# Attention schedule: per-head building of the layer-0 position-bias table, earlier or later placement of its logarithms, and shifted slots for the output scaling and projection

A Trainium2 kernel in raw Bass, reviewed for correctness before it was run.

## The reference

~~~python
import numpy as np
import jax
import jax.numpy as jnp
def _softmax(x, axis=-1):
    return jax.nn.softmax(x, axis=axis)
def _gelu(x):
    return jax.nn.gelu(x, approximate=True)
def _silu(x):
    return jax.nn.silu(x)
def _sigmoid(x):
    return jax.nn.sigmoid(x)
def _layernorm(x, axis=-1, eps=1e-05):
    m = jnp.mean(x, axis=axis, keepdims=True)
    v = jnp.var(x, axis=axis, keepdims=True)
    return (x - m) / jnp.sqrt(v + eps)
def _scatter_add(tgt, idx, src, axis=0):
    return tgt.at[idx].add(src)
def _segment_sum(src, seg, n):
    return jax.ops.segment_sum(src, seg, n)
kernel_name = 'mk_macaron_d2_jaxref_r8_62f761'
def setup_inputs(seed: int=0):
    np.random.seed(seed)
    _w = jnp.asarray
    def _L0_attn_setup():
        import jax, jax.numpy as jnp
        import numpy as np
        B, S, D_MODEL, H, D = (2, 256, 128, 16, 64)
        SCALE = 1.0 / float(np.sqrt(D))
        def _rope(t, c, s):
            d2 = t.shape[-1] // 2
            t1, t2 = (t[..., :d2], t[..., d2:])
            return jnp.concatenate([t1 * c - t2 * s, t1 * s + t2 * c], axis=-1)
        key = jax.random.key(seed)
        ks = jax.random.split(key, 5)
        x = jax.random.normal(ks[0], (B, S, D_MODEL), jnp.float32)
        qkv_w = jax.random.normal(ks[1], (3 * H * D, D_MODEL), jnp.float32) * 0.02
        out_w = jax.random.normal(ks[2], (D_MODEL, H * D), jnp.float32) * 0.02
        bias_p = jax.random.uniform(ks[3], (H, 1, 1), jnp.float32) * 2.0
        bias_a = jax.random.uniform(ks[4], (H, 1, 1), jnp.float32)
        rope_freqs = 10000.0 ** (-jnp.arange(D // 2, dtype=jnp.float32) / (D // 2))
        return {'x': x, 'qkv_w': qkv_w, 'out_w': out_w, 'bias_p': bias_p, 'bias_a': bias_a, 'rope_freqs': rope_freqs}
    _L0_attn_in = _L0_attn_setup()
    def _L0_ffn_setup():
        import jax, jax.numpy as jnp
        import numpy as np
        B, S, D, E, H, K = (64, 256, 128, 32, 512, 8)
        key = jax.random.key(seed)
        k0, k1, k2, k3 = jax.random.split(key, 4)
        x = jax.random.normal(k0, (B, S, D), jnp.float32)
        gate_w = jax.random.normal(k1, (E, D), jnp.float32) * (1.0 / np.sqrt(D))
        gate_b = jnp.zeros((E,), jnp.float32)
        w1 = jax.random.normal(k2, (E, D + 1, H), jnp.float32) * (1.0 / np.sqrt(D + 1))
        w2 = jax.random.normal(k3, (E, H + 1, D), jnp.float32) * (1.0 / np.sqrt(H + 1))
        return {'x': x, 'gate_w': gate_w, 'gate_b': gate_b, 'w1': w1, 'w2': w2}
    _L0_ffn_in = _L0_ffn_setup()
    def _L1_attn_setup():
        import math
        import jax, jax.numpy as jnp
        import numpy as np
        NUM_HEAD = 16
        BLOCK_SIZE = 256
        def get_slopes(n):
            def pow2(n):
                start = 2 ** (-2 ** (-(math.log2(n) - 3)))
                return [start * start ** i for i in range(n)]
            if math.log2(n).is_integer():
                return pow2(n)
            c = 2 ** math.floor(math.log2(n))
            return pow2(c) + get_slopes(2 * c)[0::2][:n - c]
        key = jax.random.key(seed)
        ks = jax.random.split(key, 5)
        B, T, C = (4, 256, 128)
        x = jax.random.normal(ks[0], (B, T, C), dtype=jnp.float32)
        Wq = 0.02 * jax.random.normal(ks[1], (C, C), dtype=jnp.float32)
        Wk = 0.02 * jax.random.normal(ks[2], (C, C), dtype=jnp.float32)
        Wv = 0.02 * jax.random.normal(ks[3], (C, C), dtype=jnp.float32)
        Wo = 0.02 * jax.random.normal(ks[4], (C, C), dtype=jnp.float32)
        return {'x': x, 'Wq': Wq, 'Wk': Wk, 'Wv': Wv, 'Wo': Wo}
    _L1_attn_in = _L1_attn_setup()
    def _L1_ffn_setup():
        import jax, jax.numpy as jnp
        import numpy as np
        BLOCK = 16
        _GRID = jnp.array([0.0, 0.5, 1.0, 1.5, 2.0, 3.0, 4.0, 6.0], dtype=jnp.float32)
        _MID = jnp.array([0.25, 0.75, 1.25, 1.75, 2.5, 3.5, 5.0], dtype=jnp.float32)
        def fp4_quant_dequant(x):
            shape = x.shape
            xb = x.reshape(shape[:-1] + (shape[-1] // BLOCK, BLOCK))
            scale = jnp.max(jnp.abs(xb), axis=-1, keepdims=True) / 6.0
            scale = jnp.maximum(scale, jnp.float32(1e-12))
            xn = xb / scale
            idx = jnp.searchsorted(_MID, jnp.abs(xn))
            q = _GRID[idx] * jnp.sign(xn) * scale
            return q.reshape(shape)
        def fp4_linear(x, w):
            xq = fp4_quant_dequant(x)
            wq = fp4_quant_dequant(w)
            return jnp.einsum('bsk,nk->bsn', xq, wq)
        key = jax.random.key(seed)
        k1, k2, k3, k4 = jax.random.split(key, 4)
        H, I = (128, 352)
        x = jax.random.normal(k1, (4, 512, H), dtype=jnp.float32)
        w_gate = jax.random.normal(k2, (I, H), dtype=jnp.float32) * 0.02
        w_up = jax.random.normal(k3, (I, H), dtype=jnp.float32) * 0.02
        w_down = jax.random.normal(k4, (H, I), dtype=jnp.float32) * 0.02
        return {'x': x, 'w_gate': w_gate, 'w_up': w_up, 'w_down': w_down}
    _L1_ffn_in = _L1_ffn_setup()
    _d = {'L0_attn_x': _L0_attn_in['x'], 'L0_attn_qkv_w': _L0_attn_in['qkv_w'], 'L0_attn_out_w': _L0_attn_in['out_w'], 'L0_attn_bias_p': _L0_attn_in['bias_p'], 'L0_attn_bias_a': _L0_attn_in['bias_a'], 'L0_attn_rope_freqs': _L0_attn_in['rope_freqs'], 'L0_ffn_gate_w': _L0_ffn_in['gate_w'], 'L0_ffn_gate_b': _L0_ffn_in['gate_b'], 'L0_ffn_w1': _L0_ffn_in['w1'], 'L0_ffn_w2': _L0_ffn_in['w2'], 'L1_attn_Wq': _L1_attn_in['Wq'], 'L1_attn_Wk': _L1_attn_in['Wk'], 'L1_attn_Wv': _L1_attn_in['Wv'], 'L1_attn_Wo': _L1_attn_in['Wo'], 'L1_ffn_w_gate': _L1_ffn_in['w_gate'], 'L1_ffn_w_up': _L1_ffn_in['w_up'], 'L1_ffn_w_down': _L1_ffn_in['w_down']}
    _x0 = _d['L0_attn_x']
    _d['L0_attn_x'] = jax.random.normal(jax.random.fold_in(jax.random.key(seed), 1), (4, 512, 128), dtype=_x0.dtype)
    del _x0
    return _d
def reference(L0_attn_x, L0_attn_qkv_w, L0_attn_out_w, L0_attn_bias_p, L0_attn_bias_a, L0_attn_rope_freqs, L0_ffn_gate_w, L0_ffn_gate_b, L0_ffn_w1, L0_ffn_w2, L1_attn_Wq, L1_attn_Wk, L1_attn_Wv, L1_attn_Wo, L1_ffn_w_gate, L1_ffn_w_up, L1_ffn_w_down):
    def _L0_attn_ref(x, qkv_w, out_w, bias_p, bias_a, rope_freqs):
        import jax, jax.numpy as jnp
        import numpy as np
        B, S, D_MODEL, H, D = (2, 256, 128, 16, 64)
        SCALE = 1.0 / float(np.sqrt(D))
        def _rope(t, c, s):
            d2 = t.shape[-1] // 2
            t1, t2 = (t[..., :d2], t[..., d2:])
            return jnp.concatenate([t1 * c - t2 * s, t1 * s + t2 * c], axis=-1)
        Bb, Ss, _ = x.shape
        qkv = (x @ qkv_w.T).reshape(Bb, Ss, 3, H, D)
        q = qkv[:, :, 0].transpose(0, 2, 1, 3)
        k = qkv[:, :, 1].transpose(0, 2, 1, 3)
        v = qkv[:, :, 2].transpose(0, 2, 1, 3)
        pos = jnp.arange(Ss, dtype=jnp.float32)
        ang = pos[:, None] * rope_freqs[None, :]
        c = jnp.cos(ang)[None, None]
        s = jnp.sin(ang)[None, None]
        q = _rope(q, c, s)
        k = _rope(k, c, s)
        scores = jnp.einsum('bhqd,bhkd->bhqk', q, k) * SCALE
        p = jnp.maximum(bias_p, 0.01)
        a = jnp.maximum(bias_a, 0.01)
        dist = jnp.abs(pos[None, :] - pos[:, None])
        kb = -p * jnp.log1p(a * dist)
        attn = jax.nn.softmax(scores + kb[None], axis=-1)
        out = jnp.einsum('bhqk,bhkd->bhqd', attn, v)
        out = out.transpose(0, 2, 1, 3).reshape(Bb, Ss, H * D)
        return out @ out_w.T
    def _L0_ffn_ref(x, gate_w, gate_b, w1, w2):
        import jax, jax.numpy as jnp
        import numpy as np
        B, S, D, E, H, K = (64, 256, 128, 32, 512, 8)
        b, s, d = x.shape
        logits = jnp.einsum('bsd,ed->bse', x, gate_w) + gate_b
        probs = jax.nn.softmax(logits, axis=-2)
        vals_t, idx_t = jax.lax.top_k(probs.transpose(0, 2, 1), K)
        vals = vals_t.transpose(0, 2, 1)
        idx = idx_t.transpose(0, 2, 1)
        flat_idx = idx.reshape(b, K * E)
        tok = jnp.take_along_axis(x, flat_idx[:, :, None], axis=1)
        tok = tok.reshape(b, K, E, d)
        merged = jnp.einsum('bked,bke->bed', tok, vals)
        ones = jnp.ones(merged.shape[:-1] + (1,), merged.dtype)
        h = jnp.einsum('bei,eih->beh', jnp.concatenate([merged, ones], -1), w1)
        h = jax.nn.gelu(h, approximate=False)
        o = jnp.einsum('bej,ejo->beo', jnp.concatenate([h, ones], -1), w2)
        out_tok = jnp.einsum('beo,bke->bkeo', o, vals).reshape(b, K * E, d)
        out = jnp.zeros_like(x).at[jnp.arange(b)[:, None], flat_idx].add(out_tok)
        return out
    def _L1_attn_ref(x, Wq, Wk, Wv, Wo):
        import math
        import jax, jax.numpy as jnp
        import numpy as np
        NUM_HEAD = 16
        BLOCK_SIZE = 256
        def get_slopes(n):
            def pow2(n):
                start = 2 ** (-2 ** (-(math.log2(n) - 3)))
                return [start * start ** i for i in range(n)]
            if math.log2(n).is_integer():
                return pow2(n)
            c = 2 ** math.floor(math.log2(n))
            return pow2(c) + get_slopes(2 * c)[0::2][:n - c]
        B, T, C = x.shape
        nh, hd = (NUM_HEAD, C // NUM_HEAD)
        q = (x @ Wq).reshape(B, T, nh, hd).transpose(0, 2, 1, 3)
        k = (x @ Wk).reshape(B, T, nh, hd).transpose(0, 2, 1, 3)
        v = (x @ Wv).reshape(B, T, nh, hd).transpose(0, 2, 1, 3)
        attn = jnp.einsum('bhqd,bhkd->bhqk', q, k) / jnp.sqrt(jnp.float32(hd))
        slopes = jnp.asarray(get_slopes(nh), dtype=jnp.float32)
        bias = slopes[:, None] * (jnp.arange(T, dtype=jnp.float32) - (BLOCK_SIZE - 1))
        attn = attn + bias[None, :, None, :]
        causal = jnp.tril(jnp.ones((T, T), dtype=bool))
        masked = jnp.where(causal[None, None], attn.astype(jnp.float32), jnp.finfo(jnp.float32).min)
        probs = jax.nn.softmax(masked, axis=-1)
        out = jnp.einsum('bhqk,bhkd->bhqd', probs, v)
        out = out.transpose(0, 2, 1, 3).reshape(B, T, C)
        return out @ Wo
    def _L1_ffn_ref(x, w_gate, w_up, w_down):
        import jax, jax.numpy as jnp
        import numpy as np
        BLOCK = 16
        _GRID = jnp.array([0.0, 0.5, 1.0, 1.5, 2.0, 3.0, 4.0, 6.0], dtype=jnp.float32)
        _MID = jnp.array([0.25, 0.75, 1.25, 1.75, 2.5, 3.5, 5.0], dtype=jnp.float32)
        def fp4_quant_dequant(x):
            shape = x.shape
            xb = x.reshape(shape[:-1] + (shape[-1] // BLOCK, BLOCK))
            scale = jnp.max(jnp.abs(xb), axis=-1, keepdims=True) / 6.0
            scale = jnp.maximum(scale, jnp.float32(1e-12))
            xn = xb / scale
            idx = jnp.searchsorted(_MID, jnp.abs(xn))
            q = _GRID[idx] * jnp.sign(xn) * scale
            return q.reshape(shape)
        def fp4_linear(x, w):
            xq = fp4_quant_dequant(x)
            wq = fp4_quant_dequant(w)
            return jnp.einsum('bsk,nk->bsn', xq, wq)
        gate = fp4_linear(x, w_gate)
        y = fp4_linear(x, w_up)
        h = jax.nn.silu(gate) * y
        return fp4_linear(h, w_down)
    x = L0_attn_x
    x = x + 0.5 * _L0_ffn_ref(_layernorm(x, axis=-1), L0_ffn_gate_w, L0_ffn_gate_b, L0_ffn_w1, L0_ffn_w2)
    x = x + _L0_attn_ref(_layernorm(x, axis=-1), L0_attn_qkv_w, L0_attn_out_w, L0_attn_bias_p, L0_attn_bias_a, L0_attn_rope_freqs)
    x = x + 0.5 * _L0_ffn_ref(_layernorm(x, axis=-1), L0_ffn_gate_w, L0_ffn_gate_b, L0_ffn_w1, L0_ffn_w2)
    x = x + 0.5 * _L1_ffn_ref(_layernorm(x, axis=-1), L1_ffn_w_gate, L1_ffn_w_up, L1_ffn_w_down)
    x = x + _L1_attn_ref(_layernorm(x, axis=-1), L1_attn_Wq, L1_attn_Wk, L1_attn_Wv, L1_attn_Wo)
    x = x + 0.5 * _L1_ffn_ref(_layernorm(x, axis=-1), L1_ffn_w_gate, L1_ffn_w_up, L1_ffn_w_down)
    return x
_drawn_inputs = setup_inputs
def setup_inputs(seed=0):
    import zlib
    import numpy as np
    out = dict(_drawn_inputs(seed))
    spreads = {'L0_ffn_gate_b': (0.0, 0.8)}
    factors = {'L0_attn_bias_p': 3.154,
     'L0_attn_bias_a': 3.725,
     'L0_attn_rope_freqs': 8.0,
     'L1_attn_Wq': 8.0,
     'L1_attn_Wk': 8.0,
     'L1_attn_Wv': 3.895,
     'L1_attn_Wo': 3.862,
     'L1_ffn_w_gate': 5.546,
     'L1_ffn_w_up': 5.285,
     'L1_ffn_w_down': 5.301}
    for name, (base, spread) in spreads.items():
        noise = np.random.default_rng([zlib.crc32(name.encode()), seed]).standard_normal(out[name].shape)
        drawn = base * np.exp(spread * noise) if base else spread * noise
        out[name] = jnp.asarray(drawn.astype(out[name].dtype))
    for name, factor in factors.items():
        out[name] = (out[name] * factor).astype(out[name].dtype)
    return out
~~~

## The kernel before

This version passed the check below.

Parts that the change does not touch are left out, as marked.

~~~python
import math
from contextlib import ExitStack
import numpy as np
import concourse.bass as bass
from concourse import mybir
F32 = mybir.dt.float32
I32 = mybir.dt.int32
F32R = mybir.dt.float32r
ALU = mybir.AluOpType
ACT = mybir.ActivationFunctionType
AX = mybir.AxisListType
P = 128
B, S, D = 4, 512, 128
NT = B * S // P
TB = S // P
E, H1 = 32, 512
NG, EG = 8, 4
NC1 = H1 // P
LN_EPS = 1e-5
I4, BLK = 352, 16
I4P = 384
GR = 88
BIG = 3.0e38
SLOPES = [2.0 ** (-0.5 * (h + 1)) for h in range(16)]
def at(e, sem, value):
    if isinstance(value, int) and value <= 0:
        return
    e.wait_ge(sem, value)
# ... lines 29 to 35 left out
def build(nc, a, out):
    ctx = ExitStack()
    with ctx:
        def sb(name, shape, dt=F32):
            return ctx.enter_context(nc.sbuf_tensor(name, shape, dt))
        def sem(name):
            return ctx.enter_context(nc.semaphore(name))
# ... lines 43 to 56 left out
        CT = gat[:, 2, :].rearrange("p (t m) -> p t m", t=TB)
# ... lines 58 to 68 left out
        pcol = sb("pcol", [P, 16])
        pa = sb("pa", [P, 4])
        qkscale = sb("qkscale", [P, 2])
        hmask = sb("hmask", [P, 16])
# ... lines 73 to 84 left out
        PS = ctx.enter_context(nc.psum_tensor("PS", [P, 8, 512], F32))
        phase1, phase2 = ExitStack(), ExitStack()
        def own(stack, name, shape, dt=F32):
            return stack.enter_context(nc.sbuf_tensor(name, shape, dt))
# ... lines 89 to 95 left out
        PT0 = own(phase2, "PT0", [P, 2, 2, 4, S])
        T0 = own(phase2, "T0", [P, 2, 896])
        LNB = own(phase2, "LNB", [P, 2, 896])
        kcs = own(phase2, "kcs", [P, 2, S])
# ... lines 100 to 103 left out
        SS = xflat[:, 0:2 * S].rearrange("p (r s) -> p r s", r=2)
        RB = xflat[:, 2 * S:3 * S].rearrange("p (t m) -> p t m", t=4)
        V0 = gat[:, 0, :].rearrange("p (k m) -> p k m", k=4)
        COSP = (xflat[:, 3 * S:4 * S], kcs[:, 0, :])
        SINP = (gat[:, 3, :], kcs[:, 1, :])
        HIGH = (scr[:, 5, :], gat[:, 1, :])
        OT = gat[:, 2, :]
        PP = scr[:, 0:4, :]
        RS = scr[:, 4, :]
# ... lines 113 to 158 left out
        LATE = (B - 1,)
# ... lines 160 to 172 left out
        def ln_batch(e, b):
            for t in range(TB * b, TB * b + TB):
                e.tensor_scalar(xn[:, t, :], x[:, t, :], mv[:, t, 0:1], rstd[:, t:t + 1], ALU.subtract, ALU.mult).then_inc(s_xn, 1)
        def ln_act(e, l):
            e.wait_ge(s_ln, l + 1)
# ... lines 178 to 187 left out
        def moe_pe(e, r, l):
# ... lines 189 to 246 left out
            for t in range(TB):
                e.matmul(PS[:, t, :], prob[:, t * P:(t + 1) * P], oM, start=True, stop=True).then_inc(s_y0, 1)
        def moe_act(e, r, l, after_ct=None):
            ln_act(e, l)
            for c in range(B):
# ... lines 252 to 258 left out
            for g in range(NG):
                e.wait_ge(s_h, NG * r + g + 1)
                at(e, s_htp, NG * r + g - 1)
                e.activation(hsb[:, g % 2, :], PS[:, g % 2, :], ACT.Gelu).then_inc(s_hg, 1)
        def moe_dve(e, ch, r, l, after_c=None):
            ln_scale(e, ch, l, range(B) if l == 0 else LATE)
            for b in range(B):
# ... lines 266 to 268 left out
            e.wait_ge(s_lg, r + 1)
            ch(e.tensor_scalar(prob, PS[:, 4, :], gb[:, 0:1], None, ALU.add))
            e.tensor_reduce(col[:, 0:1], prob, AX.X, ALU.max, negate=True).then_inc(s_nm, 1)
            e.wait_ge(s_ex, r + 1)
            ch(e.reciprocal(col[:, 2:3], col[:, 1:2]))
            ch(e.tensor_scalar(prob, prob, col[:, 2:3], None, ALU.mult))
            ch(e.max(top[:, :], prob))
            ch(e.match_replace(rest, top[:, :], prob, 0.0))
# ... lines 277 to 299 left out
            for t in range(TB):
                e.wait_ge(s_y0, TB * r + t + 1)
                e.scalar_tensor_tensor(xv[:, t, :, :], PS[:, t, :].rearrange("p (b d) -> p b d", b=B), 0.5,
                                       xv[:, t, :, :], ALU.mult, ALU.add)
        MAGIC = 1.5 * 2.0 ** 22
        def quant_scale(e, ch, src, sc, ri):
            ch(e.tensor_reduce(sc, src, AX.X, ALU.max, apply_absolute_value=True))
            ch(e.tensor_scalar(sc, sc, 1.0 / 6.0, 1e-12, ALU.mult, ALU.max))
            ch(e.reciprocal(ri, sc))
        def quant_magic(e, ch, src, ri, xs, ex, m):
            ch(e.scalar_tensor_tensor(xs, src, 1.0 - 2.0 ** -22, ri, ALU.mult, ALU.mult))
            ch(e.tensor_scalar(ex, xs.bitcast(I32), 0x7F800000, None, ALU.bitwise_and))
            return e.tensor_scalar(m, ex.bitcast(F32), 1.0, MAGIC, ALU.max, ALU.mult)
        def bc(sc, nb):
            return sc.unsqueeze(2).broadcast_to([sc.shape[0], nb, BLK])
        def blocks(v):
            return v.rearrange("p (n k) -> p n k", k=BLK)
        def quant_weight(e, ch, w, rows, nb):
# ... lines 318 to 323 left out
            ch(e.tensor_tensor(xs, xs, m, ALU.subtract))
            e.tensor_tensor(blocks(w), blocks(xs), bc(sc, nb), ALU.mult).then_inc(s_wq, 1)
        q8_xs, q8_m = scr[:, 0, :], scr[:, 1, :]
        q8_e = scr[:, 2, :]
# ... lines 328 to 331 left out
        NH = NT // 2
        ORDER = [("x", 0), ("x", 1), ("x", 2), ("h", 0), ("x", 3), ("h", 1)] + [("h", p) for p in range(2, NH)]
        NQ = len(ORDER)
# ... lines 335 to 398 left out
        def fp4_act(e, r, l):
# ... lines 400 to 407 left out
            def h_t(p):
                e.wait_ge(s_tph, NH * r + p + 1)
                at(e, s_dn, NH * r + p - 1)
                e.activation(f_hT[:, p % 2, :, :, :].rearrange("p k c m -> p k (c m)"), PS[:, 6:8, 0:I4P], ACT.Copy)\
                    .then_inc(s_hqT, 1)
            fp4_steps(xt, silu, h_t, lambda p: None)
        def fp4_dve(e, ch, r, l):
            ch(e.memset(f_hq[:, :, :, I4:I4P], 0.0))
            ln_scale(e, ch, l, range(B) if l == 3 else LATE)
            def quant(m):
                src, dst, (xs, ex, mm), (sc, ri) = q_operands(m)
                nb = sc.shape[-1]
                at(e, s_q2, NQ * r + m - 1)
                quant_scale(e, ch, src, sc, ri)
                quant_magic(e, ch, src, bc(ri, nb), blocks(xs), blocks(ex.bitcast(I32)), blocks(mm)).then_inc(s_q1, 1)
            def add(q):
                e.wait_ge(s_dn, NH * r + 2 * (q + 1))
                xv = x[:, TB * q:TB * q + TB, :].rearrange("p t d -> p (t d)")
                e.scalar_tensor_tensor(xv, PS[:, 1 - q % 2, :], 0.5, xv, ALU.mult, ALU.add).then_inc(s_fa, 1)
                if q not in LATE and l < 5:
                    e.wait_ge(s_fa, B * r + q + 1)
                    ln_stats(e, q)
            ln_batch(e, 0)
            ln_batch(e, 1)
            for m, (kind, k) in enumerate(ORDER):
                if kind == "x":
                    e.wait_ge(s_xn, NT * l + TB * (k + 1))
                    quant(m)
                    if k + 2 < B:
                        ln_batch(e, k + 2)
                else:
                    e.wait_ge(s_sg, NH * r + k + 1)
                    e.tensor_tensor(f_h[:, k % 2, :, :], f_sg[:, k % 2, :, :], PS[:, 4:6, 0:I4], ALU.mult).then_inc(s_hm, 1)
                    e.wait_ge(s_hm, NH * r + k + 1)
                    quant(m)
                    if k >= 4 and k % 2 == 0:
                        add(k // 2 - 2)
            add(B - 2)
            add(B - 1)
        def fp4_pool(e, ch, r):
            for m, (kind, k) in enumerate(ORDER):
                src, dst, (xs, ex, mm), (sc, ri) = q_operands(m)
                nb = sc.shape[-1]
                e.wait_ge(s_q1, NQ * r + m + 1)
                if kind == "h" and k >= 2:
                    e.wait_ge(s_tph, NH * r + k - 1)
                ch(e.tensor_tensor(xs, xs, mm, ALU.add))
                ch(e.tensor_tensor(xs, xs, mm, ALU.subtract))
                xb, scb = blocks(xs), bc(sc, nb)
                if kind == "h":
                    xb = xb.rearrange("p (t n) k -> p t n k", t=2)
                    scb = sc.rearrange("p (t n) -> p t n", t=2).unsqueeze(3).broadcast_to([P, 2, nb // 2, BLK])
                e.tensor_tensor(dst, xb, scb, ALU.mult).then_inc(s_q2, 1)
        BOTH = ("scores_in_psum", "scores_ready", "exp_ready", "recip_ready", "recip_spread", "probsT_in_psum",
                "probsT_ready", "rsum_in_psum", "rsum_ready", "v_ready", "out_in_psum", "outT_ready", "y_in_psum", "y_added")
        ONLY = (("q_in_psum", "k_in_psum", "v_in_psum", "q_rotated", "k_rotated", "q_ready", "k_ready", "q_high", "k_high",
                 "q_low", "k_low", "q_stacked", "k_stacked", "table_ready", "log_ready", "slopes_picked",
                 "qk_weights_loaded", "v_weights_loaded"),
                ("proj_in_psum", "v_in_psum", "all_v_ready", "high_ready", "low_ready", "q_masked"))
        QK = ("q", "k")
        STACKED = (4 * 16, 8 * 16)
        s_st1 = [sem(f"a1_stacks{r}_loaded") for r in range(2)]
        names = {(w, n): sem(f"a{w}_{n}") for w in (0, 1) for n in BOTH + ONLY[w]}
        def att_params(w):
            HB = 2 if w == 0 else 4
            width = (lambda qt: S) if w == 0 else (lambda qt: P * (qt + 1))
            return HB, 4 * HB, width, (8 if w == 0 else 4)
        PV_AT, RSUMS_AT, RSUMS_COPY_AT = ((3, 4, 5, 6), (3, 5, 7, 9)), (5, 10), (6, 11)
        OUT_AT, OUT_LAG, Y_AT, Y_LAG, ADD_AT = (0, 12), (2, 1), (1, 14), (2, 1), (3, 15)
        S_BANKS = ((0, 1, 0, 1, 0, 1, 0, 1), (0, 1, 4, 5) * 4)
        T_LAG, EVAC_LAG = 1, 2
        def bank_last(w, u):
            banks = S_BANKS[w]
            return next(d for d in range(1, len(banks) + 1) if banks[(u - d) % len(banks)] == banks[u])
        def g_(w, n):
            return names[(w, n)]
        PT = (PT0, PT1)
        def att_pe(e, w):
            HB, NU, width, NI = att_params(w)
            def scores(n, b, u):
                U = n * NU + u
                at(e, g_(w, "scores_ready"), U - bank_last(w, u) + 1)
                if u == 0:
                    if w == 0:
                        for k in range(2):
                            e.wait_ge(g_(0, QK[k] + "_stacked"), (n + 1) * STACKED[k])
                    else:
                        e.wait_ge(g_(1, "q_masked"), (n + 1) * 4)
                h, qt = u // 4, u % 4
                q0 = qt * P
                if w == 0:
                    lhs = QS0[:, b % 2, h, q0:q0 + P]
                    e.matmul(PS[:, S_BANKS[0][u], :], lhs, KH0[:, b % 2, h, :], start=True, stop=False)
                    last = e.matmul(PS[:, S_BANKS[0][u], :], lhs, KL0[:, b % 2, h, :], start=False, stop=True)
                else:
                    wd_ = max(width(qt), 2 * P)
                    last = e.matmul(PS[:, S_BANKS[1][u], 0:wd_], QP1[:, b % 2, h, q0:q0 + P], K4[:, b % 2, 0:wd_],
                                    start=True, stop=True)
                last.then_inc(g_(w, "scores_in_psum"), 1)
            def proj(n, b, k):
                if k == 0:
                    at(e, g_(0, "v_ready"), n - 2)
                at(e, g_(0, QK[k] + "_rotated"), n)
                if b == 0:
                    e.wait_ge(g_(0, "qk_weights_loaded"), n * 4 + 16)
                e.matmul(PS[:, 4 + k, :], wqkv[:, k, :], xT[:, b * S:(b + 1) * S], start=True, stop=True)\
                    .then_inc(g_(0, QK[k] + "_in_psum"), 1)
            def v_proj(n, b, q_before):
                if b == 0:
                    e.wait_ge(g_(0, "v_weights_loaded"), n * 4 + 16)
                e.wait_ge(g_(0, "q_rotated"), q_before + 1)
                for t in range(TB):
                    last = e.matmul(PS[:, 4, t * P:(t + 1) * P], xT[:, b * S + t * P:b * S + (t + 1) * P],
                                    wqkv[:, 2, :], start=True, stop=True, skip_group_check=True)
                last.then_inc(g_(0, "v_in_psum"), 1)
            def probs_t(n, u):
                U = n * NU + u
                e.wait_ge(g_(w, "exp_ready"), U + 1)
                at(e, g_(w, "probsT_ready"), U - 1)
                nk = width(u % 4) // P
                for k in range(nk):
                    last = e.transpose(PS[:, 2 + u % 2, k * P:(k + 1) * P], PP[:, u % 4, k * P:(k + 1) * P], ident[:, :])
                last.then_inc(g_(w, "probsT_in_psum"), 1)
            def pv(n, b, k):
                if k == 0:
                    e.wait_ge(g_(w, "probsT_ready"), (n + 1) * NU)
                    e.wait_ge(g_(w, "v_ready"), n + 1)
                    at(e, g_(w, "outT_ready"), n)
                M = P // HB
# ... lines 537 to 559 left out
            def body(i):
                for b in range(B):
                    n = i * B + b
                    first = isinstance(i, int) and n == 0
                    last_block = isinstance(i, int) and n == B * NI - 1
                    for u in range(NU):
                        if u + 2 < NU:
                            scores(n, b, u + 2)
                        elif not last_block:
                            scores(n + 1, (b + 1) % B, u + 2 - NU)
                        if w == 0:
                            ahead = not (isinstance(i, int) and n + 2 >= B * NI)
                            if u in (0, 2) and ahead:
                                proj(n + 2, (b + 2) % B, 1 if u == 0 else 0)
                            if u == 7:
                                v_proj(n, b, n + 2 if ahead else B * NI - 1)
                        if not first:
                            if u in PV_AT[w]:
                                pv(n - 1, (b - 1) % B, PV_AT[w].index(u))
                            if u == RSUMS_AT[w]:
                                rsums(n - 1)
                        if u == Y_AT[w] and not (isinstance(i, int) and n < Y_LAG[w]):
                            y(n - Y_LAG[w], i if b >= Y_LAG[w] else i - 1, (b - Y_LAG[w]) % B)
                        if u >= T_LAG:
                            probs_t(n, u - T_LAG)
                        elif not first:
                            probs_t(n - 1, NU + u - T_LAG)
            if w == 0:
                for c in range(2):
# ... lines 589 to 610 left out
                xt_pe(e, 4, 0)
                e.wait_ge(s_ld1, 16 * 7)
                for b in range(B):
                    if b + 1 < B:
                        xt_pe(e, 4, b + 1)
                    qk(b)
                    v(b)
                e.wait_ge(g_(1, "low_ready"), 2 * B)
                e.wait_ge(g_(1, "all_v_ready"), B)
            scores(0, 0, 0)
            scores(0, 0, 1)
            body(0)
            with e.Fori(1, NI - 1) as i:
                body(i)
            body(NI - 1)
            for u in range(NU - T_LAG, NU):
                probs_t(B * NI - 1, u)
            if Y_LAG[w] == 2:
                y(B * NI - 2, NI - 1, B - 2)
            for k in range(4):
                pv(B * NI - 1, B - 1, k)
            rsums(B * NI - 1)
            y(B * NI - 1, NI - 1, B - 1)
        def att_act(e, w):
            HB, NU, width, NI = att_params(w)
            def exps(n, u):
                U = n * NU + u
                e.wait_ge(g_(w, "scores_ready"), U + 1)
                at(e, g_(w, "probsT_in_psum"), U - 3)
                wd_ = width(u % 4)
                e.activation(PP[:, u % 4, 0:wd_], SS[:, u % 2, 0:wd_], ACT.Exp, bias=nmax[:, u % 4:u % 4 + 1],
                             scale=-1.0, accum_out=sums[:, u % 4:u % 4 + 1]).then_inc(g_(w, "exp_ready"), 1)
            def evac(n, b, u):
                U = n * NU + u
                e.wait_ge(g_(w, "probsT_in_psum"), U + 1)
                if u < 2:
                    at(e, g_(w, "out_in_psum"), n - 1)
                h, qt = u // 4, u % 4
                nk = width(qt) // P
                e.activation(PT[w][:, b % 2, h, 0:nk, qt * P:(qt + 1) * P],
                             PS[:, 2 + u % 2, 0:nk * P].rearrange("p (k m) -> p k m", k=nk), ACT.Copy)\
                    .then_inc(g_(w, "probsT_ready"), 1)
            def rsums(n):
                e.wait_ge(g_(w, "rsum_in_psum"), n + 1)
                at(e, g_(w, "outT_ready"), n)
                e.activation(RS, PS[:, 7, :], ACT.Copy).then_inc(g_(w, "rsum_ready"), 1)
            def v_copy(n):
                at(e, g_(0, "out_in_psum"), n)
                e.wait_ge(g_(0, "v_in_psum"), n + 1)
                e.activation(V0[:, :, :].rearrange("p k m -> p (k m)"), PS[:, 4, :], ACT.Copy).then_inc(g_(0, "v_ready"), 1)
            def high(n, k):
                e.wait_ge(g_(0, QK[k] + "_ready"), n + 1)
                at(e, g_(0, QK[k] + "_stacked"), n * STACKED[k])
                if k == 1:
                    at(e, g_(0, "scores_in_psum"), (n - 1) * NU)
                e.activation(HIGH[k].bitcast(F32R), COSP[k], ACT.Copy).then_inc(g_(0, QK[k] + "_high"), 1)
            def logs(i):
                e.wait_ge(g_(w, "slopes_picked"), i + 1)
                at(e, g_(w, "table_ready"), i)
                for h in range(2):
                    e.activation(LNB[:, h, :], dist[:, :], ACT.Ln, bias=1.0, scale=pa[:, h:h + 1]).then_inc(g_(w, "log_ready"), 1)
            def body(i):
                for b in range(B):
                    n = i * B + b
                    first = isinstance(i, int) and n == 0
                    last_block = isinstance(i, int) and n == B * NI - 1
                    for u in range(NU):
                        exps(n, u)
                        if u >= EVAC_LAG:
                            evac(n, b, u - EVAC_LAG)
                        elif not first:
                            evac(n - 1, b - 1, NU + u - EVAC_LAG)
                        if u == RSUMS_COPY_AT[w] and not first:
                            rsums(n - 1)
                        if w == 0:
                            if u == 0 and not first:
                                v_copy(n - 1)
                            if u in (5, 7) and not (isinstance(i, int) and n + 2 >= B * NI):
                                high(n + 2, 1 if u == 5 else 0)
                            if b == 1 and u == 3 and not (isinstance(i, int) and i == NI - 1):
                                logs(i + 1)
            if w == 0:
                for c in range(B):
                    xt_act(e, 1, c)
                for n in range(2):
                    for k in (1, 0):
                        high(n, k)
                    if n == 0:
                        logs(0)
            else:
                xt_act(e, 4, 0)
                for b in range(B):
                    if b + 1 < B:
                        xt_act(e, 4, b + 1)
                    for k in range(2):
                        e.wait_ge(g_(1, "proj_in_psum"), 2 * b + k + 1)
                        e.activation(QK1[:, k, 0, b * S:(b + 1) * S].bitcast(F32R), PS[:, 4 + 2 * (b % 2) + k, :], ACT.Copy,
                                     scale=qkscale[:, k:k + 1]).then_inc(g_(1, "high_ready"), 1)
                    e.wait_ge(g_(1, "v_in_psum"), b + 1)
                    e.activation(V1[:, TB * b:TB * b + TB, :].rearrange("p t m -> p (t m)"), PS[:, 2 + b % 2, :], ACT.Copy)\
                        .then_inc(g_(1, "all_v_ready"), 1)
            body(0)
            with e.Fori(1, NI - 1) as i:
                body(i)
            body(NI - 1)
            n = B * NI - 1
            for u in range(NU - EVAC_LAG, NU):
                evac(n, B - 1, u)
            if w == 0:
                v_copy(n)
            rsums(n)
        def att_dve(e, ch, w):
            HB, NU, width, NI = att_params(w)
            def add_max(n, b, u):
                h, qt = u // 4, u % 4
                wd_ = width(qt)
                u0 = 384 - P * qt
                if w == 0:
                    bias, scale = T0[:, h, u0:u0 + wd_], -0.125
                else:
                    bias, scale = D1[:, u0:u0 + wd_], -SLOPES[4 * b + h]
                e.tensor_tensor_reduce(SS[:, u % 2, 0:wd_], PS[:, S_BANKS[w][u], 0:wd_], bias,
                                       scale=scale, scalar=BIG, op0=ALU.add, op1=ALU.min,
                                       accum_out=nmax[:, u % 4:u % 4 + 1]).then_inc(g_(w, "scores_ready"), 1)
            def step(n, b, u, first):
                U = n * NU + u
                e.wait_ge(g_(w, "scores_in_psum"), U + 1)
                if not (first and u < 2):
                    e.wait_ge(g_(w, "exp_ready"), U - 1)
                    recip(n, u - 2, b) if u >= 2 else recip(n - 1, NU + u - 2, b - 1)
                add_max(n, b, u)
            def recip(n, u, b):
                e.reciprocal(rsum[:, b % 2, u:u + 1], sums[:, u % 4:u % 4 + 1]).then_inc(g_(w, "recip_ready"), 1)
            def out_t(n):
                e.wait_ge(g_(w, "out_in_psum"), n + 1)
                e.wait_ge(g_(w, "rsum_ready"), n + 1)
                at(e, g_(w, "y_in_psum"), n)
                e.tensor_tensor(OT, PS[:, 6, :], RS, ALU.mult).then_inc(g_(w, "outT_ready"), 1)
            def rope(n, k, part):
                if part == 0:
                    e.wait_ge(g_(0, QK[k] + "_in_psum"), n + 1)
                    at(e, g_(0, QK[k] + "_low"), n)
                    e.tensor_tensor(COSP[k], PS[:, 4 + k, :], cosT[:, :], ALU.mult)
                elif part == 1:
                    at(e, g_(0, QK[k] + "_stacked"), n * STACKED[k])
                    e.tensor_tensor(SINP[k][0:64, :], PS[64:128, 4 + k, :], sinT[64:128, :], ALU.mult)
                elif part == 2:
                    e.tensor_tensor(SINP[k][64:128, :], PS[0:64, 4 + k, :], sinT[0:64, :], ALU.mult)\
                        .then_inc(g_(0, QK[k] + "_rotated"), 1)
                else:
                    e.wait_ge(g_(0, QK[k] + "_rotated"), n + 1)
                    e.tensor_tensor(COSP[k], COSP[k], SINP[k], ALU.add).then_inc(g_(0, QK[k] + "_ready"), 1)
            def mask(n, i, b):
                e.wait_ge(s_st1[b % 2], (i * 2 + b // 2) * 128 + 128)
                at(e, g_(w, "scores_in_psum"), (n - 1) * NU)
                for h in range(4):
                    e.tensor_scalar(QP1[:, b % 2, h, :], Q4[:, b % 2, :], hmask4[:, h:h + 1], None, ALU.mult)\
                        .then_inc(g_(1, "q_masked"), 1)
            def add_y(n, i, b):
                e.wait_ge(g_(w, "y_in_psum"), n + 1)
                at(e, g_(w, "y_added"), n)
                xv = x[:, TB * b:TB * b + TB, :] if w == 0 else x[:, bass.ds(i * TB, TB), :]
                xv = xv.rearrange("p t d -> p (t d)")
                e.tensor_tensor(xv, PS[:, 7, :], xv, ALU.add).then_inc(g_(w, "y_added"), 1)
                if w == 0 and isinstance(i, int) and i == NI - 1 and b not in LATE:
                    e.wait_ge(g_(0, "y_added"), n + 1)
                    ln_stats(e, b)
            def pick(i):
                j = 2 * i
                e.tensor_copy(pa[:, 0:2], acol[:, bass.ds(j, 2)])
                e.tensor_copy(pa[:, 2:4], pcol[:, bass.ds(j, 2)]).then_inc(g_(w, "slopes_picked"), 1)
            def table(i):
                at(e, g_(w, "scores_ready"), i * (B * NU))
                e.wait_ge(g_(w, "log_ready"), 2 * i + 2)
                e.wait_ge(g_(w, "slopes_picked"), i + 1)
                e.tensor_scalar(T0[:, 0, :], LNB[:, 0, :], pa[:, 2:3], None, ALU.mult)
                e.tensor_scalar(T0[:, 1, :], LNB[:, 1, :], pa[:, 3:4], None, ALU.mult).then_inc(g_(w, "table_ready"), 1)
                e.wait_ge(g_(w, "table_ready"), i + 1)
            def body(i):
                for b in range(B):
                    n = i * B + b
                    first = isinstance(i, int) and n == 0
                    last_block = isinstance(i, int) and n == B * NI - 1
                    for u in range(NU):
                        if w == 0 and b == 0 and u == 0 and not first:
                            table(i)
                        step(n, b, u, first)
                        if w == 0 and not (isinstance(i, int) and n + 2 >= B * NI):
                            for k, part in {2: ((1, 0), (1, 1), (1, 2)), 3: ((1, 3),), 4: ((0, 0), (0, 1)),
                                            5: ((0, 2),), 6: ((0, 3),)}.get(u, ()):
                                rope(n + 2, k, part)
                        if w == 1 and u == NU - 5 and not last_block:
                            mask(n + 1, i if b < B - 1 else i + 1, (b + 1) % B)
                        if w == 1 and u == 0 and b and isinstance(i, int) and i == NI - 1:
                            e.wait_ge(g_(1, "y_added"), n - 1)
                            ln_stats(e, b - 1)
                        if u == OUT_AT[w] and not (isinstance(i, int) and n < OUT_LAG[w]):
                            out_t(n - OUT_LAG[w])
                        if u == ADD_AT[w] and not (isinstance(i, int) and n < Y_LAG[w]):
                            add_y(n - Y_LAG[w], i if b >= Y_LAG[w] else i - 1, (b - Y_LAG[w]) % B)
                        if w == 0 and b == 0 and u == 7 and not (isinstance(i, int) and i == NI - 1):
                            pick(i + 1)
            if w == 0:
                pick(0)
                for b in range(B):
                    ln_batch(e, b)
                for n in range(2):
                    for k in (1, 0):
                        if n == 0 and k == 0:
                            e.wait_ge(s_tp, 4 * 1 + B)
                        for part in range(4):
                            rope(n, k, part)
                    if n == 0:
                        table(0)
            else:
                def low(b):
                    for k in range(2):
                        e.wait_ge(g_(1, "high_ready"), 2 * b + k + 1)
                        e.scalar_tensor_tensor(QK1[:, k, 1, b * S:(b + 1) * S], PS[:, 4 + 2 * (b % 2) + k, :], qkscale[:, k:k + 1],
                                               QK1[:, k, 0, b * S:(b + 1) * S], ALU.mult, ALU.subtract).then_inc(g_(1, "low_ready"), 1)
                for b in range(B):
                    ln_batch(e, b)
                for b in range(B):
                    low(b)
                e.wait_ge(s_d1, 1)
                mask(0, 0, 0)
            body(0)
            with e.Fori(1, NI - 1) as i:
                body(i)
            body(NI - 1)
            n = B * NI - 1
            for u in (NU - 2, NU - 1):
                e.wait_ge(g_(w, "exp_ready"), n * NU + u + 1)
                recip(n, u, B - 1)
            if Y_LAG[w] == 2:
                out_t(n - 1)
                add_y(n - 1, NI - 1, B - 2)
            out_t(n)
            add_y(n, NI - 1, B - 1)
        def att_pool(e, ch, w):
            HB, NU, width, NI = att_params(w)
            def low(n, k):
                e.wait_ge(g_(0, QK[k] + "_high"), n + 1)
                e.tensor_tensor(SINP[k], COSP[k], HIGH[k], ALU.subtract).then_inc(g_(0, QK[k] + "_low"), 1)
            def v_part(n, i, b):
                e.tensor_copy(VS1[:, b % 2, :, :, 0:8],
                              V1[:, bass.ds(i * TB, TB), 32 * b:32 * b + 32].rearrange("p k (j d) -> p k j d", j=4))\
                    .then_inc(g_(w, "v_ready"), 1)
            def spread(n, b):
                e.wait_ge(g_(w, "recip_ready"), (n + 1) * NU)
                at(e, g_(w, "rsum_in_psum"), n)
                shape = [P, TB, HB, P // HB]
                e.tensor_tensor(RB[:, :, :].rearrange("p t (h m) -> p t h m", h=HB),
                                rsum[:, b % 2, 0:NU].rearrange("p (h t) -> p t h", t=TB).unsqueeze(3).broadcast_to(shape),
                                one[:, 0:1].unsqueeze(2).unsqueeze(3).broadcast_to(shape), ALU.mult).then_inc(g_(w, "recip_spread"), 1)
            def body(i):
                for b in range(B):
                    n = i * B + b
                    last_block = isinstance(i, int) and n == B * NI - 1
                    if not (isinstance(i, int) and n == 0):
                        if w == 1:
                            at(e, g_(1, "out_in_psum"), n - 1)
                        spread(n - 1, (b - 1) % B)
                        if w == 1:
                            v_part(n, i, b)
                    if w == 0 and not (isinstance(i, int) and n + 2 >= B * NI):
                        low(n + 2, 1)
                        low(n + 2, 0)
                    if last_block:
                        spread(n, b)
            if w == 1:
                ch(e.memset(VS1[:, :, :, :, :], 0.0))
# ... lines 883 to 892 left out
        def att0_sp(e):
            def weights(i, k):
                src = a["wqkv"][i, :, :] if isinstance(i, int) else a["wqkv"][bass.ds(i, 1), :, :].rearrange("a p m -> (a p) m")
                if k == 0:
                    at(e, g_(0, "q_in_psum"), i * 4)
# ... lines 898 to 913 left out
            def body(i, last):
                for b in range(B):
                    n = i * B + b
                    if b == 0 and not (isinstance(i, int) and i == 0):
                        weights(i, 1)
                    if b == 1 and not last:
                        weights(i + 1, 0)
                    if not (last and b >= 2):
                        stacks(n + 2, b, 1)
                        stacks(n + 2, b, 0)
# ... lines 924 to 932 left out
        def att1_sp(e):
# ... lines 934 to 942 left out
            def body(i, last):
                for b in range(B):
                    if not (last and b == B - 1):
                        stacks(i * B + b + 1, i if b < B - 1 else i + 1, (b + 1) % B)
            e.wait_ge(g_(1, "low_ready"), 2)
# ... lines 948 to 975 left out
        TWO_PI = 2.0 * math.pi
# ... lines 977 to 979 left out
        RND = 1.5 * 2.0 ** 23
        def prep_dve(e, ch):
            e.wait_ge(s_con, 4)
            e.wait_ge(s_ldc, 16 * 8)
            ang, k, r = scr[:, 0, :], scr[:, 1, :], scr[:, 2, :]
            ch(e.tensor_scalar(ang, cosT[:, :], freq[:, 0:1], None, ALU.mult))
            ch(e.tensor_scalar(k, ang, 1.0 / TWO_PI, RND, ALU.mult, ALU.add))
            ch(e.tensor_scalar(k, k, RND, None, ALU.subtract))
            ch(e.scalar_tensor_tensor(r, k, -C1, ang, ALU.mult, ALU.add))
            ch(e.scalar_tensor_tensor(r, k, -C2, r, ALU.mult, ALU.add))
            ch(e.scalar_tensor_tensor(r, k, -C3, r, ALU.mult, ALU.add))
            ch(e.tensor_scalar(ang, r, math.pi / 2, None, ALU.add))
            ch(e.tensor_scalar(k, ang, math.pi, -TWO_PI, ALU.is_gt, ALU.mult))
            ch(e.tensor_tensor(ang, ang, k, ALU.add))
            lim = 3.1415925
            ch(e.tensor_scalar(ang, ang, lim, -lim, ALU.min, ALU.max))
            e.tensor_scalar(r, r, lim, -lim, ALU.min, ALU.max).then_inc(s_trig, 1)
            e.tensor_scalar(acol[:, :], acol[:, :], 0.01, None, ALU.max)
            e.wait_ge(s_con, 5)
            ch(e.tensor_reduce(hmask4[:, :], hmask[:, :].rearrange("p (c j) -> p j c", j=4), AX.X, ALU.add))
            ch(e.tensor_scalar(pcol[:, :], pcol[:, :], 0.01, -8.0, ALU.max, ALU.mult))
            e.wait_ge(s_trg, 2)
            ch(e.tensor_scalar(sinT[64:128, :], sinT[64:128, :], -1.0, None, ALU.mult))
            for half in range(2):
                quant_weight(e, ch, wraw[0:GR, 4 * half:4 * half + 4, :].rearrange("p j d -> p (j d)"), GR, 4 * D // BLK)
# ... lines 1005 to 1156 left out
_OUT = (B, S, D)
def kernel(**inputs):
# ... lines 1159 to 1180 left out
    aps = {k[3:]: nc.dram_tensor(k, a.shape, _mybir.dt.from_np(a.dtype), kind="ExternalInput").ap() for k, a in arrays.items()}
    out = nc.dram_tensor("out", _OUT, _mybir.dt.from_np(_np.dtype("float32")), kind="ExternalOutput").ap()
# ... lines 1183 to 1186 left out
~~~

## The change

The layer-0 bias table `T0` was built for both heads in one step at the start of each head pair, which stalled the score pipeline there. The change builds each half as soon as the last scores that read it are done: head 0 near the end of the previous pair's last batch, head 1 just after the new pair has started. The logarithms move to the third batch of the pair, and `table_ready` now counts halves instead of whole tables. The output scaling of attention 1 and the output projection of attention 0 each move one unit later, so the engines wait less on each other.

~~~diff
--- before.py
+++ after.py
@@ -472,9 +472,9 @@
             HB = 2 if w == 0 else 4
             width = (lambda qt: S) if w == 0 else (lambda qt: P * (qt + 1))
             return HB, 4 * HB, width, (8 if w == 0 else 4)
         PV_AT, RSUMS_AT, RSUMS_COPY_AT = ((3, 4, 5, 6), (3, 5, 7, 9)), (5, 10), (6, 11)
-        OUT_AT, OUT_LAG, Y_AT, Y_LAG, ADD_AT = (0, 12), (2, 1), (1, 14), (2, 1), (3, 15)
+        OUT_AT, OUT_LAG, Y_AT, Y_LAG, ADD_AT = (0, 13), (2, 1), (2, 14), (2, 1), (3, 15)
         S_BANKS = ((0, 1, 0, 1, 0, 1, 0, 1), (0, 1, 4, 5) * 4)
         T_LAG, EVAC_LAG = 1, 2
         def bank_last(w, u):
             banks = S_BANKS[w]
@@ -665,9 +665,9 @@
                     at(e, g_(0, "scores_in_psum"), (n - 1) * NU)
                 e.activation(HIGH[k].bitcast(F32R), COSP[k], ACT.Copy).then_inc(g_(0, QK[k] + "_high"), 1)
             def logs(i):
                 e.wait_ge(g_(w, "slopes_picked"), i + 1)
-                at(e, g_(w, "table_ready"), i)
+                at(e, g_(w, "table_ready"), 2 * i)
                 for h in range(2):
                     e.activation(LNB[:, h, :], dist[:, :], ACT.Ln, bias=1.0, scale=pa[:, h:h + 1]).then_inc(g_(w, "log_ready"), 1)
             def body(i):
                 for b in range(B):
@@ -675,8 +675,10 @@
                     first = isinstance(i, int) and n == 0
                     last_block = isinstance(i, int) and n == B * NI - 1
                     for u in range(NU):
                         exps(n, u)
+                        if w == 0 and b == 2 and u == 1 and not (isinstance(i, int) and i == NI - 1):
+                            logs(i + 1)
                         if u >= EVAC_LAG:
                             evac(n, b, u - EVAC_LAG)
                         elif not first:
                             evac(n - 1, b - 1, NU + u - EVAC_LAG)
@@ -686,10 +688,8 @@
                             if u == 0 and not first:
                                 v_copy(n - 1)
                             if u in (5, 7) and not (isinstance(i, int) and n + 2 >= B * NI):
                                 high(n + 2, 1 if u == 5 else 0)
-                            if b == 1 and u == 3 and not (isinstance(i, int) and i == NI - 1):
-                                logs(i + 1)
             if w == 0:
                 for c in range(B):
                     xt_act(e, 1, c)
                 for n in range(2):
@@ -778,28 +778,30 @@
             def pick(i):
                 j = 2 * i
                 e.tensor_copy(pa[:, 0:2], acol[:, bass.ds(j, 2)])
                 e.tensor_copy(pa[:, 2:4], pcol[:, bass.ds(j, 2)]).then_inc(g_(w, "slopes_picked"), 1)
-            def table(i):
-                at(e, g_(w, "scores_ready"), i * (B * NU))
-                e.wait_ge(g_(w, "log_ready"), 2 * i + 2)
+            def table(i, h):
+                at(e, g_(w, "scores_ready"), i * (B * NU) - 4 * (1 - h))
+                e.wait_ge(g_(w, "log_ready"), 2 * i + h + 1)
                 e.wait_ge(g_(w, "slopes_picked"), i + 1)
-                e.tensor_scalar(T0[:, 0, :], LNB[:, 0, :], pa[:, 2:3], None, ALU.mult)
-                e.tensor_scalar(T0[:, 1, :], LNB[:, 1, :], pa[:, 3:4], None, ALU.mult).then_inc(g_(w, "table_ready"), 1)
-                e.wait_ge(g_(w, "table_ready"), i + 1)
+                e.tensor_scalar(T0[:, h, :], LNB[:, h, :], pa[:, 2 + h:3 + h], None, ALU.mult).then_inc(g_(w, "table_ready"), 1)
             def body(i):
                 for b in range(B):
                     n = i * B + b
                     first = isinstance(i, int) and n == 0
                     last_block = isinstance(i, int) and n == B * NI - 1
                     for u in range(NU):
-                        if w == 0 and b == 0 and u == 0 and not first:
-                            table(i)
+                        if w == 0 and b == 0 and u % 4 == 0:
+                            e.wait_ge(g_(0, "table_ready"), 2 * i + u // 4 + 1)
                         step(n, b, u, first)
                         if w == 0 and not (isinstance(i, int) and n + 2 >= B * NI):
                             for k, part in {2: ((1, 0), (1, 1), (1, 2)), 3: ((1, 3),), 4: ((0, 0), (0, 1)),
                                             5: ((0, 2),), 6: ((0, 3),)}.get(u, ()):
                                 rope(n + 2, k, part)
+                        if w == 0 and b == B - 1 and u == 5 and not (isinstance(i, int) and i == NI - 1):
+                            table(i + 1, 0)
+                        if w == 0 and b == 0 and u == 1:
+                            table(i, 1)
                         if w == 1 and u == NU - 5 and not last_block:
                             mask(n + 1, i if b < B - 1 else i + 1, (b + 1) % B)
                         if w == 1 and u == 0 and b and isinstance(i, int) and i == NI - 1:
                             e.wait_ge(g_(1, "y_added"), n - 1)
@@ -820,9 +822,9 @@
                             e.wait_ge(s_tp, 4 * 1 + B)
                         for part in range(4):
                             rope(n, k, part)
                     if n == 0:
-                        table(0)
+                        table(0, 0)
             else:
                 def low(b):
                     for k in range(2):
                         e.wait_ge(g_(1, "high_ready"), 2 * b + k + 1)
~~~

## The check

The check is the build for the chip, then a run in the instruction-level simulator with its race detector on. The run must end, and the outputs must be finite and agree with the reference within bounds. The ways it can end:

A. it passes
B. a data race: two accesses to the same memory (SBUF, PSUM or DRAM) that nothing orders, a PSUM bank conflict among them
C. a semaphore race: a wait that different increments can meet, or an increment or clear that is not ordered with a wait and can change what the wait sees
D. deadlock or hang: instructions wait on each other for ever, whether the build finds the cycle, the simulator stops, or the run times out
E. NaN or inf turns up in an output or on the way
F. wrong values: finite, but they differ from the reference by more than the check allows
G. a read of memory that was never written or still holds another tile's data, or an access out of bounds
H. the build refuses the kernel: no space, an operand or instruction that the hardware rules do not allow, or a check of the builder such as low-precision accumulation
I. the chip stops the program with an error

## The review, before the run

For `w == 0` there are 8 units per block and 4 blocks per trip, over trips i = 0 to 7. Head `h` reads only `T0[:, h, :]`, in units 4h to 4h+3.

**`table_ready` counts.** DVE issues `table(0, 0)` in the prologue. After that, each trip issues `table(i, 1)` at b=0, u=1 and `table(i+1, 0)` at b=3, u=5. So `table(i, h)` is increment number 2i+h+1.
- The reader waits `2 * i + u // 4 + 1` at u=0 and u=4 of b=0, which are exactly those numbers.
- `logs(i+1)` waits for `2 * (i + 1)`, which is `table(i, 1)`, so both halves of `LNB` have been read before either is overwritten.
- Trip 6, the last of the `Fori`, issues `logs(7)` and `table(7, 0)`. The peeled last trip issues only `table(7, 1)`. Nothing is missing or doubled.

**`T0` overwrite.** The last reader of head 0 in the trip before i is U = 32(i-1)+27, so `scores_ready` must reach 32i-4. The last reader of head 1 is U = 32i-1, so the count must reach 32i. The wait `i * (B * NU) - 4 * (1 - h)` gives both. The units after the early write, u=6 and 7 of b=3, read head 1. Those around u=1 of b=0 read head 0. The two halves are disjoint in memory.

**`log_ready`.** `logs(i)` makes increments 2i+1 and 2i+2, and `table(i, h)` waits for 2i+h+1.

**`pa`.** `pick(i+1)` at b=0, u=7 overwrites both pairs of columns. ACT's reads in `logs(i)` are over, because `table(i, 1)` waited for `log_ready` 2i+2. DVE's own reads are over, because u=4 waited for `table_ready` 2i+2. `table(i+1, 0)` waits for `slopes_picked` i+2, so it reads the new slopes. `table(i, 1)` at u=1 still finds the slopes of pair i.

**Deadlock around the logarithms.** ACT at b=2, u=1 needs DVE's b=0, u=1 and b=0, u=7, both two blocks back. DVE at b=3, u=5 needs ACT's b=2, u=1. In the prologue `table(0, 0)` needs `logs(0)`, which follows `high(0, *)`, and `rope(0, *)` feeds those first. No cycle.

**Projection of attention 0, `Y_AT` 1 to 2.**
- `y(n-2)` now follows `scores(n, 4)` and `proj(n+2, 0)` on PE. The first needs DVE's step 2 of block n. The second needs `v_ready` n (ACT u=0) and `q_rotated` n+2 (block n-1). All of these precede DVE's `add_y(n-2)` at u=3.
- `out_t(n-2)` at u=0 already waits for `rsum_ready`, so bank 7 has been drained before `y` writes it.
- `rsums(n-1)` stays at u=5, after `add_y` at u=3, so the alternation of bank 7 is unchanged.
- `OT` is guarded by `at(e, g_(w, "y_in_psum"), n)`.

**Attention 1, `OUT_AT` 12 to 13.** ACT copies the row sums at u=11, DVE scales at u=13, PE projects at u=14 and DVE adds at u=15. Before `y`, PE's `scores(n+1, 0)` needs `scores_ready` 16n+13 (step 12) and `mask(n+1)` from u=11. DVE's steps 14 and 15 need scores that PE issued at u=12 and u=13. No cycle. `pv(n)` and the next `rsums` need this `outT_ready` only in the next block.

**Shapes and numerics.** `pa[:, 2 + h:3 + h]` picks the same column as before, and the arithmetic on `T0` is identical. The symbolic waits use the same kinds of expression as `(n - 1) * NU` and `2 * i + 2`, which built before. No buffer is added.

**Least trusted.** The bodies of `y` and `rsums` on PE are not shown, so their exact waits on bank 7 are inferred from the neighbouring code. A hidden use of the old `table_ready` count would also matter, though no shown code suggests one.

A 0.91, B 0.03, C 0.01, D 0.03, E 0.003, F 0.01, G 0.003, H 0.003, I 0.001.

Forecast: A

## The result

The version passed the check.

## Which parts matter

Each of these was run through the same check:

- the change without its part at lines 476 to 476 (from `OUT_AT, OUT_LAG, Y_AT, Y_LAG, ADD_AT = (0, 12), (2, 1), (1, 14), (2, 1`) of the kernel before: passed the check

## Why

The version passed, and it passed again with the `OUT_AT` and `Y_AT` line put back to its old values. The table rework therefore holds by itself, and the new slots hold on top of it (`OUT_LAG` and `Y_LAG` did not change). The new slots without the table rework were not run. What follows is reasoning from the printed code.

**Counts of `table_ready`.** The prologue issues `table(0, 0)`, increment 1. Each trip then issues `table(i, 1)` as number 2i+2 and `table(i + 1, 0)` as number 2i+3. The peeled trip 7 issues only `table(7, 1)`, number 16. The reader waits for `2 * i + u // 4 + 1`, that is 2i+1 before unit 0 and 2i+2 before unit 4. Each is the half that the next four units read.

**Overwriting head 0 early.** `table(i + 1, 0)` stands after `step` at b=3, u=5. By then DVE has issued 32i+30 score units, and the wait for the next pair is 32(i+1)-4 = 32i+28, which is exactly the last head-0 unit (b=3, u=3). The term `- 4 * (1 - h)` is what makes this reachable. Without it the wait would be 32i+32. Units 6 and 7, which bring the count there, stand later in the same DVE queue, so DVE would wait for itself and hang (not run).

**Overwriting head 1.** `table(i, 1)` runs at b=0, u=1 and waits for 32i, all units of the previous pair. Units 1 to 3 read only `T0[:, 0, :]`. Unit 4 waits for the new half.

**`pa`.** `table(i, 1)` reads `pa[:, 3:4]` at u=1 and `pick(i + 1)` overwrites it at u=7, after the wait at u=4 has seen 2i+2. ACT's reads are over too, because `table(i, 1)` waited for `log_ready` 2i+2. Placing `pick(i + 1)` before `table(i, 1)` would let head 1 read the next pair's slope, and the wait for `slopes_picked` i+1 would not order that read after the new write: wrong values or a reported race (not run).

**`LNB`.** `logs(i + 1)` waits for 2(i+1), so both halves have been read. The same order also follows from `slopes_picked`, since `pick(i + 1)` comes after the wait at u=4. The new count states the dependency directly, but another path already implies it.

**Projection of attention 0.** PE comes to `y(n-2)` at u=2, after `scores(n, 4)`, which needs `scores_ready` 8n+3, DVE's step 2. DVE waits for `y` in `add_y` at u=3, after that step, so no cycle forms. With `Y_AT` at 4 the score before `y` would be unit 6, needing 8n+5, DVE's step 4. DVE would stand in `add_y` at u=3 before that step, and both would wait for ever (not run). At u=2, `y` now also stands behind `proj(n+2, 0)`. Its waits on `v_ready` and `q_rotated` are met by earlier work, and its weight wait has the same value as the one `proj(n+2, 1)` passed at u=0.

**Scaling of attention 1.** `out_t(n-1)` follows step 13. PE reaches `y` at u=14, behind `scores(n+1, 0)`, which needs 16n+13 (step 12) and the masks from u=11. Steps 14 and 15 use scores that PE issued at u=12 and u=13, before `y`. `add_y` at u=15 comes after all of them.

**Not settled.** The bodies of `y` and `rsums` on PE are left out, so their waits on bank 7 are not visible; the passing run covers them only as a whole. No timing is printed, so whether the stalls shrank is unknown.

## On a chip

PSUM bank 7 is shared by PE (`rsums`, `y`), ACT (the `RS` copy) and DVE (`add_y`), and the Trainium skill's page "PSUM — Partial Sum Buffer" says that two engines on one bank and quadrant at once raise an error, with no arbitration. Safety there rests on semaphore waits that are partly left out of the code, and nothing shown reports a run on a chip or the time saved.

## The review in hindsight

The forecast was right. The deciding step was numbering the increments, "So `table(i, h)` is increment number 2i+h+1", and matching that against both readers and the peeled last trip. The second was computing the overwrite thresholds 32i-4 and 32i from the last units that read each head.

There is a real gap. For the moved projection the review says that `proj(n+2, 0)` needs `v_ready` and `q_rotated`, but that call has a third wait. When the target batch is 0, `e.wait_ge(g_(0, "qk_weights_loaded"), n * 4 + 16)` also stands ahead of `y`, and it depends on a DMA. It is harmless, because `proj(n+2, 1)` at u=0 waits for the same value, but the review did not close it.

The review showed that the chosen slots work without saying how much room they have. Working out that `Y_AT` of 4 against `ADD_AT` of 3 would form a cycle makes the argument stronger. It was correct to name the hidden bodies of `y` and `rsums` as the least trusted place.

## What to carry to other kernels

When one semaphore starts to count halves where it counted wholes, number every increment in issue order over prologue, loop and peeled trips, and check each wait against that list. When work moves earlier in a queue, compare its wait value with what that same queue has already issued: a threshold met only by later instructions of the same engine hangs. When a step moves to a later slot, list every wait that now stands in front of it, and check that the engine waiting for that step has already done what those waits need.
